# A change to a kernel

A Trainium2 kernel in raw Bass. Each change is traced through the code before it is run; then its result is given, and at the end why.

## The inputs

The reference program's inputs, by name, type and shape:

~~~text
x: float32 [64, 128, 512]
ctx_2048: float32 [64, 128, 512]
L0_attn_Wq: float32 [512, 512]
L0_attn_bq: float32 [512]
L0_attn_Wk: float32 [512, 512]
L0_attn_bk: float32 [512]
L0_attn_Wv: float32 [512, 512]
L0_attn_bv: float32 [512]
L0_attn_Wo: float32 [512, 512]
L0_attn_bo: float32 [512]
L0_xattn_Wi: float32 [1536, 16]
L0_xattn_bi: float32 [16]
L0_xattn_Wf: float32 [1536, 16]
L0_xattn_bf: float32 [16]
L0_xattn_ln_scale: float32 [512]
L0_ffn_select_weight: float32 [8, 512, 8]
L0_ffn_select_mean_diff: float32 [8, 512]
L0_ffn_imp_center: float32 [8]
L0_ffn_imp_slope: float32 [8]
L0_ffn_lora_update: float32 [8, 512, 8]
L0_ffn_lora_degen: float32 [8, 512, 8]
L0_ffn_bias_w: float32 [8, 512]
L0_ffn_debias_w: float32 [8, 512]
~~~

## The kernel

This version passes the check below. Parts that the changes do not touch are left out, as marked.

~~~python
from collections import namedtuple
from contextlib import ExitStack
import concourse.bass as bass
from concourse import mybir
ALU = mybir.AluOpType
ACT = mybir.ActivationFunctionType
AX_X = mybir.AxisListType.X
F32 = mybir.dt.float32
F32R = mybir.dt.float32r
BF16 = mybir.dt.bfloat16
P = 128
NT = 64
E = 512
CH = E // P
H = 16
D = E // H
HD = D + 1
G = 16
GW = 32 + H
NX = 8
NR = 8
NW = 2 * NX * NR + NX
NL = NX * NR + NX
# ... lines 24 to 30 stand in the diff
        self.k, self.regs, self.dma, self.u = k, regs, dma, u
    def older(self, n):
        return Tile(self.k - n, self.regs, self.dma, self.u)
    def parity(self):
        return self.k % 2
    def real(self):
        return self.regs is not None or 0 <= self.k < NT
    def index(self):
        return self.k if self.u is None else self.u * 2 + self.k
def upto(tile, back=0):
    if tile.regs is None:
        return min(max(tile.k + 1 - back, 0), NT)
    return tile.regs[tile.k + 1 - back]
def upto_quarter(tile, j):
    if tile.regs is None:
        return 4 * tile.k + j + 1
    return tile.regs[("quarter", 4 * tile.k + j + 1)]
def landed(tile, pieces):
    if tile.dma is None:
        return 16 * pieces * (tile.k // 2 + 1)
    return tile.dma[(pieces, tile.k // 2 + 1)]
def stored(tile):
    return 16 * tile.k if tile.dma is None else tile.dma[("out", tile.k)]
def bass_decoder(nc, x, ctx, wq, wk, wv, wo, bqkv, bo, rope, ident, mask_l, mask_r, head_rows,
                 w_gate, b_gate, ln_scale, w_expert, debias, degen, expert_rows, out):
    with ExitStack() as stack:
# ... lines 57 to 60 left out
        w_high = [sb(f"w{n}_high", [P, CH, E], F32R) for n in "qkvo"]
        w_low = [sb(f"w{n}_low", [P, CH, E], F32R) for n in "qkvo"]
        bias3 = sb("bias3", [P, 3 * E], BF16)
        bias_mid = sb("bias_mid", [1, 3 * E], BF16)
        ones_bf = sb("ones_bf", [P, P], BF16)
        ones_f = sb("ones_f", [P, P])
        bo_sb = sb("bo_sb", [P, E])
        id_sb = sb("id_sb", [P, P])
# ... lines 69 to 74 left out
        lns_sb = sb("lns_sb", [P, E])
        wx_sb = sb("wx_sb", [P, CH, NW])
        debias_sb = sb("debias_sb", [P, CH, NX])
        wx_prod = sb("wx_prod", [P, CH, NW])
        wx_shift = sb("wx_shift", [P, NW])
        degen_sb = sb("degen_sb", [NL, E])
        xrow_sb = sb("xrow_sb", [P, 3, NX])
        half_neg = sb("half_neg", [P, H])
        zeros = sb("zeros", [H, P])
        xb = [sb(f"xb{i}", [P, E]) for i in range(2)]
        xr = [sb(f"xr{i}", [P, E]) for i in range(2)]
        x_high = sb("x_high", [P, CH, P], F32R)
        x_low = sb("x_low", [P, CH, P], F32R)
        QT = sb("QT", [P, E])
        KT = sb("KT", [P, E])
        VT = sb("VT", [P, E])
        VG = sb("VG", [P, CH, P])
# ... lines 92 to 96 left out
        O_high = sb("O_high", [P, E], F32R)
        O_low = sb("O_low", [P, E], F32R)
        r1 = sb("r1", [P, E])
# ... lines 100 to 103 left out
        x1 = [sb(f"x1_{i}", [P, E]) for i in range(2)]
        cb = [sb(f"cb{i}", [P, E]) for i in range(2)]
# ... lines 106 to 120 left out
        Dx = [sb(f"Dx{i}", [P, 4, CH, P]) for i in range(2)]
# ... lines 122 to 127 left out
        sq = sb("sq", [P, H, D])
# ... lines 129 to 131 left out
        r2 = sb("r2", [P, E])
# ... lines 133 to 136 left out
        x2 = [sb(f"x2_{i}", [P, E]) for i in range(2)]
# ... lines 138 to 140 left out
        fz = sb("fz", [P, 2 * NX * NR])
        fz2 = sb("fz2", [P, NX, NR])
        f_sc = sb("f_sc", [P, NX])
        f_n1 = sb("f_n1", [P, NX])
        f_n2 = sb("f_n2", [P, NX])
        f_n3 = sb("f_n3", [P, NX])
        f_s = sb("f_s", [P, NX])
        f_u = sb("f_u", [P, NX])
        f_v = sb("f_v", [P, NX])
        f_e = sb("f_e", [P, NX])
        f_e1 = sb("f_e1", [P, NX])
        gate = sb("gate", [P, NX])
        g_max = sb("g_max", [P, 1])
        g_key = sb("g_key", [P, NX])
        g_kmax = sb("g_kmax", [P, 1])
        g_rest = [sb(f"g_rest{i}", [P, 1]) for i in range(2)]
        L = sb("L", [P, NL])
        LT = sb("LT", [NL, P])
        y3 = [sb(f"y3_{i}", [P, E]) for i in range(2)]
        st3 = sb("st3", [P, 6])
        mv3 = sb("mv3", [P, 2])
        ve3 = sb("ve3", [P, 1])
        rs3 = sb("rs3", [P, 1])
# ... lines 164 to 171 stand in the diff
            x1T_ps x1T_sb cT_ps cT_sb c1_ps c1_sb gate_ps gs_sb gabs_sb gexp_sb gln_sb logf_sb
            Fs_sb a_sb M_sb FM_sb aT_ps acol_sb QK_ps H_ps Hs_sb sq_sb
            hn0_sb hn1_sb hn2_sb hnn_sb hvar_sb hve_sb hrs_sb y1_sb y2_sb r2_sb
            st2_sb mv2_sb ve2_sb rs2_sb x2_sb rs2sq_sb
# ... lines 176 to 195 stand in the diff
            (xrow_sb[:], expert_rows.unsqueeze(0).broadcast_to([P, 3, NX])),
        ]
        CONST_IN = 16 * len(consts)
        def flat(t):
            return t[:].rearrange("p w v n -> p (w v n)")
        def chunks(t):
            return t[:].rearrange("p c n -> p (c n)")
        def edge(eng, t, *pairs):
            if t.regs is None:
                for semaphore, back in pairs:
                    eng.wait_ge(semaphore, upto(t, back))
        def steps(eng, step, stop=NT):
            for k in range(PEEL):
                step(Tile(k))
            with eng.Fori(PEEL // 2, stop // 2) as u:
                regs = {k: eng.snap(u * 2 + k) for k in range(-LAGS - 2, 3)}
                dma = {(n, k): eng.snap(u * (16 * n) + 16 * n * k) for n in (1, 4) for k in range(-1, 2)}
                dma |= {("out", k): eng.snap(u * 32 + 16 * k) for k in range(-LAGS, 2)}
                for k in range(2):
                    step(Tile(k, regs, dma, u))
            for k in range(stop, NT + LAGS):
                step(Tile(k))
        x_v = x.rearrange("b (u v w) e -> b w v u e", v=4, w=4)
# ... lines 219 to 226 stand in the diff
                    sp.dma_start(rows, x_v[t.index(), w]).then_inc(
                        s.x_in[t.parity()], 16)
            def load_res(t):
                sp.dma_start(xr[t.parity()][:], x[t.index()]).then_inc(s.r_in[t.parity()], 16)
            def load_ctx(t):
                sp.dma_start(cb[t.parity()][:], ctx[t.index()]).then_inc(s.c_in[t.parity()], 16)
            def store(t):
                sp.wait_ge(s.yo_sb, upto(t))
                sp.dma_start(out[t.index()], yo[:]).then_inc(s.y_out, 16)
            def spread_M(t):
                sp.wait_ge(s.M_sb, upto(t))
                edge(sp, t, (s.Dx_sb[3], 2))
                sp.dma_start(m_dram[t.parity()], M_row[:]).then_inc(s.m_out, 16)
                sp.wait_ge(s.m_out, stored(t.older(-1)))
# ... lines 241 to 251 stand in the diff
                if n2.real():
                    sp.wait_ge(s.xT_ps, upto(n2, 2))
                    load_x(n2)
                if n1.real():
                    sp.wait_ge(s.cT_ps, upto(n1, 2))
                    load_ctx(n1)
                    sp.wait_ge(s.r1_sb, upto(n1, 2))
                    load_res(n1)
                if f.real():
                    store(f)
                if c.real():
                    spread_M(c)
            steps(sp, step, NT - 2)
            sp.wait_ge(s.y_out, 16 * NT)
        @block.tensor
        def _(pe):
            mm = nc.tensor.matmul
            def transposes(dst, src):
                for c in range(CH):
                    last = nc.tensor.transpose(dst[:, c * P:(c + 1) * P], src[:, c * P:(c + 1) * P], id_sb[:])
                return last
            def bias(b, n):
                mm(bank[b][:], ones_bf[:], bias3[:, n * E:(n + 1) * E], start=True, stop=False)
            def product(b, high, low, n, first):
                for c in range(CH):
                    mm(bank[b][:], high[:, c, :], w_high[n][:, c, :], start=first and c == 0, stop=False)
                    mm(bank[b][:], high[:, c, :], w_low[n][:, c, :], start=False, stop=False)
                for c in range(CH):
                    last = mm(bank[b][:], low[:, c, :], w_high[n][:, c, :], start=False, stop=c == CH - 1)
                return last
            def p_xT(t):
                pe.wait_ge(s.x_in[t.parity()], landed(t, 4))
# ... lines 284 to 301 stand in the diff
            def p_VG(t):
                pe.wait_ge(s.VT_sb, upto(t))
                edge(pe, t, (s.QT_sb, 0), (s.fn1_sb, 4))
                transposes(bank[4], VT).then_inc(s.VG_ps, 1)
            def a_S(t):
                for j in range(4):
                    pe.wait_ge(s.C_sb[j], upto(t, 2))
                edge(pe, t, (s.QT_sb, 0), (s.KT_sb, 0), (s.Ohigh_sb, 1), (s.Olow_sb, 1))
                for w in range(4):
                    mm(quad[:, w, 0:P], pair_l[:], pair_r[:], start=True, stop=True, skip_group_check=True)
                for v in range(4):
                    for c in range(4):
                        cols = slice(v * P + 32 * c, v * P + 32 * c + 32)
                        for w in range(4):
                            rows = slice(32 * w, 32 * w + 32)
                            last = mm(quad[32 * c:32 * c + 32, w, 32 * v:32 * v + 32], QT[rows, cols], KT[rows, cols],
                                      start=False, stop=True, skip_group_check=True, tile_position=(32 * w, 32 * c))
                last.then_inc(s.S_ps, 1)
            def a_O(t):
                pe.wait_ge(s.pads_set, PADS)
                pe.wait_ge(s.PT_sb, upto(t))
                pe.wait_ge(s.VG_sb, upto(t))
                edge(pe, t, (s.sub_sb, 0), *[(s.C_sb[j], 2) for j in range(4)])
                for v in range(4):
                    for w in range(4):
                        for c in range(4):
                            rows = slice(32 * c, 32 * c + 32)
                            last = mm(quad[32 * w:32 * w + 32, c, 32 * v:32 * v + 32], VG[rows, v, 32 * w:32 * w + 32],
                                      PT[rows, w, v, :], start=True, stop=True, skip_group_check=True,
# ... lines 331 to 336 stand in the diff
                low = O_low[:].rearrange("p (c n) -> p c n", n=P)
                product(5, high, low, 3, True).then_inc(s.proj_ps, 1)
            def m_cT(t):
                pe.wait_ge(s.c_in[t.parity()], landed(t, 1))
                edge(pe, t, (s.xlow_sb, 0), (s.r1_sb, 1), (s.x1T_sb, 1))
                transposes(bank[5], cb[t.parity()]).then_inc(s.cT_ps, 1)
            def m_c1(t):
                edge(pe, t, (s.cT_sb, 0), (s.gs_sb, 0), (s.Hs_sb, 1))
                for c in range(CH):
                    last = mm(bank[7][:, c * P:(c + 1) * P], cT[t.parity()][:, c, :], center[:], start=True, stop=True)
                last.then_inc(s.c1_ps, 1)
            def m_x1T(t):
                pe.wait_ge(s.x1_sb, upto(t))
                edge(pe, t, (s.cT_sb, 0), (s.xlow_sb, -1), (s.r1_sb, 0))
                transposes(bank[5], x1[t.parity()]).then_inc(s.x1T_ps, 1)
            def m_gate(t):
                pe.wait_ge(s.x1T_sb, upto(t))
                edge(pe, t, (s.cT_sb, 0), (s.c1_sb, 1), (s.Hs_sb, 2))
                for n in range(CH):
                    mm(bank[7][0:GW, 0:P], wg_sb[:, 0, n, :], x1T[t.parity()][:, n, :], start=(n == 0), stop=False)
                for n in range(CH):
                    last = mm(bank[7][0:GW, 0:P], wg_ctx[:, n, :], cT[t.parity()][:, n, :], start=False,
                              stop=(n == CH - 1))
                last.then_inc(s.gate_ps, 1)
            def m_aT(t):
                pe.wait_ge(s.pads_set, PADS)
# ... lines 363 to 365 left out
                nc.tensor.transpose(bank[6][:, 0:H], a_row[:], id_sb[0:H, 0:H])
                nc.tensor.transpose(bank[6][:, H:2 * H], FM[:], id_sb[0:H, 0:H]).then_inc(s.aT_ps, 1)
            def m_QK(t):
                for j in range(3):
                    pe.wait_ge(s.Dm_sb[j], upto(t))
                edge(pe, t, (s.x1T_sb, 0), (s.cT_sb, 0), (s.sub_sb, -1), (s.Ohigh_sb, -1), (s.Olow_sb, -1))
                for n in range(CH):
                    for j in range(4):
                        rows = slice(32 * j, 32 * j + 32)
                        last = mm(quad[:, j, n * P:(n + 1) * P], cT[t.parity()][rows, n, :], x1T[t.parity()][rows, n, :],
                                  start=True, stop=True)
                last.then_inc(s.QK_ps, 1)
            def m_H(t):
                pe.wait_ge(s.LT_sb, upto(t, 3))
                for j in range(4):
                    pe.wait_ge(s.C_sb[j], upto(t))
                edge(pe, t, (s.c1_sb, 0), (s.acol_sb, 0), (s.y3_sb, 4), (s.x2T_sb, 2), (s.KT_sb, -2), (s.gs_sb, -1))
                for h in range(H):
                    last = mm(bank[6 + h // 8][:, (h % 8) * HD:(h % 8 + 1) * HD], Dx[t.parity()][:, h % 4, h // 4, :],
                              c1[:, h, :], start=True, stop=True)
                last.then_inc(s.H_ps, 1)
            def x_x2T(t):
                pe.wait_ge(s.x2_sb, upto(t))
                edge(pe, t, (s.Hs_sb, -1), (s.acol_sb, -2), (s.y3_sb, 2), (s.KT_sb, -3), (s.LT_sb, 2))
                transposes(bank[6], x2[t.parity()]).then_inc(s.x2T_ps, 1)
            def x_F(t):
                pe.wait_ge(s.x2T_sb, upto(t))
                pe.wait_ge(s.QT_sb, upto(t, -4))
                edge(pe, t, (s.VT_sb, -3), (s.VG_sb, -3))
                for c in range(CH):
                    last = mm(bank[4][:, 0:NW], x2T[:, c, :], wx_sb[:, c, :], start=(c == 0), stop=(c == CH - 1))
                last.then_inc(s.F_ps, 1)
            def x_LT(t):
                pe.wait_ge(s.L_sb, upto(t))
                pe.wait_ge(s.KT_sb, upto(t, -5))
                edge(pe, t, (s.Hs_sb, -2), (s.acol_sb, -3), (s.y3_sb, 1), (s.x2T_sb, -1))
                nc.tensor.transpose(bank[6][0:NL, 0:P], L[:], id_sb[:]).then_inc(s.LT_ps, 1)
            def x_Y(t):
# ... lines 404 to 420 stand in the diff
                    a_S(b)
                if d.real():
                    m_H(d)
                if b.real():
                    p_v(b)
                    m_cT(b)
                if c.real():
                    m_aT(c)
                    m_c1(c)
                if b.real():
                    p_VG(b)
                if g.real():
                    x_Y(g)
                if a.real():
                    p_xT(a)
# ... lines 436 to 455 left out
        def _(act):
            go = nc.scalar.activation
            def p_xT(t):
                act.wait_ge(s.xT_ps, upto(t))
                edge(act, t, (s.q_ps, 1), (s.k_ps, 1), (s.v_ps, 1))
                go(chunks(x_high), bank[5][:], ACT.Copy).then_inc(s.xhigh_sb, 1)
            def p_VG(t):
                act.wait_ge(s.VG_ps, upto(t))
                edge(act, t, (s.O_ps, 1))
                go(chunks(VG), bank[4][:], ACT.Copy).then_inc(s.VG_sb, 1)
            def a_exp(t):
                act.wait_ge(s.sub_sb, upto(t))
                edge(act, t, (s.sum_sb, 1), (s.PT_sb, 1))
                go(flat(ex), flat(ex), ACT.Exp).then_inc(s.ex_sb, 1)
            def a_O(t):
                act.wait_ge(s.O_ps, upto(t))
                edge(act, t, (s.proj_ps, 1))
                go(O_high[:].rearrange("p (g c n) -> p c g n", c=4, n=2),
                   quad[:, :, 0:P].rearrange("p c (g n) -> p c g n", n=2), ACT.Copy).then_inc(s.Ohigh_sb, 1)
            def m_cT(t):
                act.wait_ge(s.cT_ps, upto(t))
                edge(act, t, (s.c1_ps, 2), (s.gate_ps, 2), (s.QK_ps, 2))
                go(chunks(cT[t.parity()]), bank[5][:], ACT.Copy).then_inc(s.cT_sb, 1)
            def m_c1(t):
                act.wait_ge(s.c1_ps, upto(t))
                edge(act, t, (s.H_ps, 1))
                go(c1[:, :, 0:D], bank[7][:].rearrange("p (h d) -> p h d", d=D), ACT.Copy).then_inc(s.c1_sb, 1)
            def m_x1T(t):
                act.wait_ge(s.x1T_ps, upto(t))
                edge(act, t, (s.gate_ps, 2), (s.QK_ps, 2))
                go(chunks(x1T[t.parity()]), bank[5][:], ACT.Copy).then_inc(s.x1T_sb, 1)
            def m_gs(t):
                act.wait_ge(s.gate_ps, upto(t))
                edge(act, t, (s.gabs_sb, 1), (s.logf_sb, 1), (s.a_sb, 1))
                go(gs[:], bank[7][0:GW, 0:P], ACT.Identity, bias=bg_sb[:]).then_inc(s.gs_sb, 1)
            def m_softplus(t):
                act.wait_ge(s.gabs_sb, upto(t))
                go(g_exp[32:GW, :], g_abs[32:GW, :], ACT.Exp).then_inc(s.gexp_sb, 1)
                act.wait_ge(s.gexp_sb, upto(t))
                edge(act, t, (s.logf_sb, 1))
                go(g_ln[32:GW, :], g_exp[32:GW, :], ACT.Ln, bias=1.0).then_inc(s.gln_sb, 1)
            def m_acol(t):
                act.wait_ge(s.aT_ps, upto(t))
                edge(act, t, (s.hn0_sb, 2))
                go(a_col[t.parity()][:], bank[6][:, 0:H], ACT.Copy)
                go(eFM[t.parity()][:], bank[6][:, H:2 * H], ACT.Exp, scale=-1.0).then_inc(s.acol_sb, 1)
            def m_Dx(t, j):
# ... lines 503 to 506 left out
                for n in range(CH):
                    h = 4 * n + j
                    last = go(Dx[t.parity()][:, j, n, :], Mb[t.parity()][:, h, :], ACT.Exp,
                              bias=a_col[t.parity()][:, h:h + 1], scale=-1.0)
                last.then_inc(s.Dx_sb[j], 1)
            def m_Hs(t):
                act.wait_ge(s.H_ps, upto(t))
                edge(act, t, (s.hn1_sb, 1), (s.y1_sb, 1))
                for m in range(2):
                    last = go(Hs[:, 8 * m:8 * m + 8, :], bank[6 + m][:, 0:8 * HD].rearrange("p (h d) -> p h d", d=HD),
                              ACT.Copy)
                last.then_inc(s.Hs_sb, 1)
            def r_sq(t):
                act.wait_ge(s.Hs_sb, upto(t))
                edge(act, t, (s.hvar_sb, 1))
                go(sq[:], Hs[:, :, 0:D], ACT.Square).then_inc(s.sq_sb, 1)
            def x_x2T(t):
                act.wait_ge(s.x2T_ps, upto(t))
                edge(act, t, (s.F_ps, 1))
                go(chunks(x2T), bank[6][:], ACT.Copy).then_inc(s.x2T_sb, 1)
            def x_exp(t):
                act.wait_ge(s.fv_sb, upto(t))
                edge(act, t, (s.fe1_sb, 1))
                go(f_e[:], f_v[:], ACT.Exp, scale=-1.0).then_inc(s.fe_sb, 1)
            def x_LT(t):
                act.wait_ge(s.LT_ps, upto(t))
# ... lines 533 to 549 stand in the diff
                    x_exp(f)
                if b.real():
                    m_cT(b)
                if c.real():
# ... lines 554 to 560 stand in the diff
                if c.real():
                    m_c1(c)
                    m_Dx(c, 2)
                    m_Dx(c, 0)
                    m_Dx(c, 1)
                if e.real():
                    x_x2T(e)
                if c.real():
                    m_Dx(c, 3)
                if b.real():
                    m_x1T(b)
                    m_gs(b)
                    m_softplus(b)
                if f.real():
                    x_LT(f)
# ... lines 576 to 581 left out
        def _(pool):
            tt = nc.gpsimd.tensor_tensor
            def p_xres(t):
                pool.wait_ge(s.r_in[t.parity()], landed(t, 1))
                pool.wait_ge(s.r1_sb, upto(t, 2))
                tt(xr[t.parity()][:], xr[t.parity()][:], bo_sb[:], ALU.add).then_inc(s.xres_sb, 1)
            def a_scale(t):
                pool.wait_ge(s.rec_sb, upto(t))
                tt(ex[:], ex[:], w_rec[:].unsqueeze(3).broadcast_to([P, 4, 4, 32]), ALU.mult).then_inc(s.exn_sb, 1)
            def m_mask(t, j):
                pool.wait_ge(s.pads_set, PADS)
                pool.wait_ge(s.Dx_sb[j], upto(t))
                nc.gpsimd.affine_select(Dx[t.parity()][:, j], Dx[t.parity()][:, j], compare_op=ALU.is_ge, fill=0.0, base=0,
                                        pattern=[[0, CH], [1, P]],
                                        channel_multiplier=-1).then_inc(s.Dm_sb[j], 1)
            def r_pow(t):
                pool.wait_ge(s.hve_sb, upto(t))
                edge(pool, t, (s.y1_sb, 1))
                tt(h_rs[:], h_ve[:], half_neg[:], ALU.pow).then_inc(s.hrs_sb, 1)
            def r_y2(t):
                pool.wait_ge(s.y1_sb, upto(t))
                tt(r2[:], r2[:], lns_sb[:], ALU.mult).then_inc(s.y2_sb, 1)
            def r_r2(t):
                pool.wait_ge(s.y2_sb, upto(t))
                edge(pool, t, (s.x1_sb, 0))
                tt(r2[:], r2[:], x1[t.parity()][:], ALU.add).then_inc(s.r2_sb, 1)
            def rsqrt(t, ve, rs, ve_sem, rs_sem, used):
# ... lines 609 to 623 stand in the diff
                    p_xres(a)
                if c.real():
                    m_mask(c, 0)
                    m_mask(c, 1)
                if d.real():
                    r_r2(d)
                if b.real():
                    rsqrt(b, ve1, rs1, s.ve1_sb, s.rs1_sb, s.x1_sb)
                if c.real():
                    m_mask(c, 3)
                if a.real():
                    a_scale(a)
                if d.real():
                    rsqrt(d, ve2, rs2, s.ve2_sb, s.rs2_sb, s.x2_sb)
                if c.real():
# ... lines 639 to 647 left out
        def _(dve):
            tt = nc.vector.tensor_tensor
            ts = nc.vector.tensor_scalar
            stt = nc.vector.scalar_tensor_tensor
            red = nc.vector.tensor_reduce
            def turn(dst, b):
                return nc.vector.transpose(dst[:].rearrange("p (g h n) -> p h g n", h=H, n=2), bank[b][:])
            def p_QT(t):
                dve.wait_ge(s.q_ps, upto(t))
                edge(dve, t, (s.S_ps, 1))
                turn(QT, 4).then_inc(s.QT_sb, 1)
# ... lines 659 to 666 left out
            def p_low(t):
                dve.wait_ge(s.xhigh_sb, upto(t))
                edge(dve, t, (s.q_ps, 1), (s.k_ps, 1), (s.v_ps, 1))
                tt(chunks(x_low), bank[5][:], chunks(x_high), ALU.subtract).then_inc(s.xlow_sb, 1)
# ... lines 671 to 674 left out
            def a_sub(t):
                dve.wait_ge(s.max_sb, upto(t))
                edge(dve, t, (s.PT_sb, 1))
                tt(ex[:], scores, neg_max[:].unsqueeze(3).broadcast_to([P, 4, 4, 32]), ALU.add).then_inc(s.sub_sb, 1)
# ... lines 679 to 689 left out
            def a_low(t):
                dve.wait_ge(s.Ohigh_sb, upto(t))
                edge(dve, t, (s.proj_ps, 1))
                tt(O_low[:].rearrange("p (g c n) -> p c g n", c=4, n=2),
                   quad[:, :, 0:P].rearrange("p c (g n) -> p c g n", n=2),
                   O_high[:].rearrange("p (g c n) -> p c g n", c=4, n=2), ALU.subtract).then_inc(s.Olow_sb, 1)
            def norm_stats(t, r, st, mv, ve, st_sem, mv_sem, ve_sem):
                edge(dve, t, (ve_sem, 1))
                nc.vector.bn_stats(st[:], r[:]).then_inc(st_sem, 1)
                dve.wait_ge(s.pads_set, PADS)
# ... lines 700 to 702 left out
                ts(ve[:], mv[:, 1:2], LN_EPS, None, ALU.add).then_inc(ve_sem, 1)
            def a_r1(t):
                dve.wait_ge(s.proj_ps, upto(t))
                dve.wait_ge(s.xres_sb, upto(t))
                tt(r1[:], bank[5][:], xr[t.parity()][:], ALU.add).then_inc(s.r1_sb, 1)
# ... lines 708 to 711 left out
            def a_x1(t):
                dve.wait_ge(s.rs1_sb, upto(t))
                edge(dve, t, (s.r2_sb, 2), (s.x1T_ps, 2))
                ts(x1[t.parity()][:], r1[:], mv1[:, 0:1], rs1[:], ALU.subtract, ALU.mult).then_inc(s.x1_sb, 1)
            def m_abs(t):
                dve.wait_ge(s.gs_sb, upto(t))
                edge(dve, t, (s.gexp_sb, 1))
                stt(out=g_abs[32:GW, :], in0=gs[32:GW, :], scalar=-1.0, in1=gs[32:GW, :], op0=ALU.mult,
                    op1=ALU.min).then_inc(s.gabs_sb, 1)
            def m_scan(t):
                dve.wait_ge(s.gln_sb, upto(t))
                stt(out=log_f[:], in0=gs[32:GW, :], scalar=0.0, in1=g_ln[32:GW, :], op0=ALU.min,
                    op1=ALU.subtract).then_inc(s.logf_sb, 1)
# ... lines 725 to 729 left out
                tt(a_row[:], gs[0:H, :], Fs[:], ALU.subtract).then_inc(s.a_sb, 1)
                dve.wait_ge(s.a_sb, upto(t))
                if t.regs is not None or t.k >= 1:
# ... lines 733 to 736 left out
                tt(FM[:], Fs[:], M_row[:], ALU.add).then_inc(s.FM_sb, 1)
            def m_C(t, j):
                dve.wait_ge(s.QK_ps, upto(t))
                dve.wait_ge(s.Dm_sb[j], upto(t))
                stt(out=Dx[t.parity()][:, j], in0=quad[:, j, :].rearrange("p (c n) -> p c n", n=P),
                    scalar=float(D) ** -0.5, in1=Dx[t.parity()][:, j], op0=ALU.mult, op1=ALU.mult).then_inc(s.C_sb[j], 1)
            def r_norm(t):
                dve.wait_ge(s.Hs_sb, upto(t))
                dve.wait_ge(s.acol_sb, upto(t))
                stt(out=h_n0[:], in0=Hs[:, :, D], scalar=-1.0, in1=eFM[t.parity()][:], op0=ALU.mult,
                    op1=ALU.max).then_inc(s.hn0_sb, 1)
                dve.wait_ge(s.hn0_sb, upto(t))
                tt(h_n1[:], Hs[:, :, D], h_n0[:], ALU.max).then_inc(s.hn1_sb, 1)
                dve.wait_ge(s.hn1_sb, upto(t))
                ts(h_n2[:], h_n1[:], ML_EPS, 1e18, ALU.add, ALU.min).then_inc(s.hn2_sb, 1)
                dve.wait_ge(s.hn2_sb, upto(t))
                stt(out=h_nn[:], in0=h_n2[:], scalar=ML_EPS, in1=h_n2[:], op0=ALU.mult, op1=ALU.mult).then_inc(s.hnn_sb, 1)
            def r_var(t):
# ... lines 755 to 759 left out
                stt(out=h_ve[:], in0=h_var[:], scalar=1.0 / D, in1=h_nn[:], op0=ALU.mult, op1=ALU.add).then_inc(s.hve_sb, 1)
            def r_y(t):
                dve.wait_ge(s.hrs_sb, upto(t))
                dve.wait_ge(s.x2_sb, upto(t, 1))
                tt(r2[:].rearrange("p (h d) -> p h d", d=D), Hs[:, :, 0:D],
                   h_rs[:].unsqueeze(2).broadcast_to([P, H, D]), ALU.mult).then_inc(s.y1_sb, 1)
# ... lines 766 to 769 left out
            def r_x2(t):
                dve.wait_ge(s.rs2_sb, upto(t))
                tt(rs2sq[:], rs2[:], rs2[:], ALU.mult).then_inc(s.rs2sq_sb, 1)
                dve.wait_ge(s.y3_sb, upto(t, 2))
                edge(dve, t, (s.x2T_ps, 2))
                ts(x2[t.parity()][:], r2[:], mv2[:, 0:1], rs2[:], ALU.subtract, ALU.mult)
                dve.wait_ge(s.rs2sq_sb, upto(t))
                ts(x2sq[t.parity()][:], mv2[:, 1:2], rs2sq[:], float(E), ALU.mult, ALU.mult).then_inc(s.x2_sb, 1)
            nw = NX * NR
            def x_shift(t):
                dve.wait_ge(s.F_ps, upto(t))
                edge(dve, t, (s.L_sb, 1), (s.fn2_sb, 1))
                tt(fz[:], bank[4][:, 0:2 * nw], wx_shift[:, 0:2 * nw], ALU.subtract).then_inc(s.fz_sb, 1)
                stt(out=f_n1[:], in0=bank[4][:, 2 * nw:NW], scalar=-2.0, in1=wx_shift[:, 2 * nw:NW],
                    op0=ALU.mult, op1=ALU.add).then_inc(s.fn1_sb, 1)
            def x_choose(t):
                dve.wait_ge(s.fz_sb, upto(t))
                tt(fz2[:], fz[:, 0:nw].rearrange("p (n r) -> p n r", r=NR),
                   fz[:, 0:nw].rearrange("p (n r) -> p n r", r=NR), ALU.mult).then_inc(s.fz2_sb, 1)
                dve.wait_ge(s.fn1_sb, upto(t))
                dve.wait_ge(s.x2_sb, upto(t))
                ts(f_n2[:], f_n1[:], x2sq[t.parity()][:], None, ALU.add).then_inc(s.fn2_sb, 1)
# ... lines 792 to 796 left out
                tt(f_s[:], f_sc[:], f_n3[:], ALU.mult).then_inc(s.fs_sb, 1)
                dve.wait_ge(s.fs_sb, upto(t))
                tt(f_u[:], f_s[:], xrow_sb[:, 0, :], ALU.subtract).then_inc(s.fu_sb, 1)
                dve.wait_ge(s.fu_sb, upto(t))
                edge(dve, t, (s.fe_sb, 1))
                tt(f_v[:], f_u[:], xrow_sb[:, 1, :], ALU.mult).then_inc(s.fv_sb, 1)
            def x_gate(t):
                dve.wait_ge(s.fe_sb, upto(t))
                ts(f_e1[:], f_e[:], 1.0, None, ALU.add).then_inc(s.fe1_sb, 1)
# ... lines 806 to 810 left out
                stt(out=g_key[:], in0=gate[:], scalar=g_max[:], in1=xrow_sb[:, 2, :], op0=ALU.is_equal,
                    op1=ALU.mult).then_inc(s.gkey_sb, 1)
                edge(dve, t, (s.y3_sb, 2))
                ts(g_rest[t.parity()][:], g_max[:], -1.0, 2.0, ALU.mult, ALU.add)
# ... lines 815 to 818 left out
                ts(L[:, nw:NL], g_key[:], g_kmax[:], g_max[:], ALU.is_equal, ALU.mult).then_inc(s.oh_sb, 1)
                dve.wait_ge(s.oh_sb, upto(t))
                tt(L[:, 0:nw].rearrange("p (n r) -> p n r", r=NR),
                   fz[:, nw:2 * nw].rearrange("p (n r) -> p n r", r=NR),
                   L[:, nw:NL].unsqueeze(2).broadcast_to([P, NX, NR]), ALU.mult).then_inc(s.L_sb, 1)
            def x_y3(t):
                dve.wait_ge(s.Y_ps, upto(t))
                dve.wait_ge(s.x2_sb, upto(t))
                edge(dve, t, (s.yo_sb, 2))
                stt(out=y3[t.parity()][:], in0=x2[t.parity()][:], scalar=g_rest[t.parity()][:], in1=bank[6][:],
                    op0=ALU.mult, op1=ALU.add).then_inc(s.y3_sb, 1)
            def x_stats(t):
                dve.wait_ge(s.y3_sb, upto(t))
                edge(dve, t, (s.rs3_sb, 1))
                norm_stats(t, y3[t.parity()], st3, mv3, ve3, s.st3_sb, s.mv3_sb, s.ve3_sb)
            def x_yo(t):
                dve.wait_ge(s.rs3_sb, upto(t))
                dve.wait_ge(s.y_out, stored(t))
                ts(yo[:], y3[t.parity()][:], mv3[:, 0:1], rs3[:], ALU.subtract, ALU.mult).then_inc(s.yo_sb, 1)
# ... lines 838 to 844 stand in the diff
            dve.wait_ge(s.center_set, 3)
            for n in range(2):
                row = slice(32 * n, 32 * n + 1)
                nc.vector.memset(pair_l[row, :].rearrange("p (g n) -> p g n", n=2)[:, :, n], 1.0).then_inc(s.center_set, 1)
                last = nc.vector.memset(pair_r[row, :].rearrange("p (g n) -> p g n", n=2)[:, :, 1 - n], -1e30)
# ... lines 850 to 864 stand in the diff
                tt(bias_rest[n], bias_in[n], bias3[0:1, cols], ALU.subtract).then_inc(s.bias_step, 1)
                dve.wait_ge(s.bias_step, 5 * n + 2)
                nc.vector.tensor_copy(bias_mid[:, cols], bias_rest[n]).then_inc(s.bias_step, 1)
# ... lines 868 to 894 stand in the diff
                if f.real():
                    x_choose(f)
                if b.real():
                    a_sum(b)
                    a_rec(b)
                if d.real():
                    r_norm(d)
                if b.real():
                    p_VT(b)
                    a_PT(b)
                if d.real():
# ... lines 906 to 912 stand in the diff
                if g.real():
                    x_stats(g)
                if b.real():
                    a_low(b)
                if d.real():
                    r_y(d)
                if f.real():
                    x_gate(f)
                if a.real():
                    p_QT(a)
                if b.real():
                    a_r1(b)
                    a_stats(b)
                    a_x1(b)
                if a.real():
                    p_KT(a)
                if c.real():
                    for j in (1, 3, 0, 2):
                        m_C(c, j)
                if g.real():
                    x_yo(g)
                if e.real():
                    x_shift(e)
                if b.real():
                    m_abs(b)
                if d.real():
# ... lines 939 to 944 stand in the diff
    import numpy as np
    import concourse.bacc as bacc
    from concourse.bass_utils import run_bass_kernel_spmd as run
    i = {n: np.ascontiguousarray(a) for n, a in inputs.items()}
    pair = np.arange(E).reshape(H, D // 2, 2).transpose(0, 2, 1).reshape(E)
    token = np.arange(P) % 32 * 4 + np.arange(P) // 32
    inv = (1.0 / 10000.0 ** (np.arange(0, D, 2, dtype=np.float32) / np.float32(D))).astype(np.float32)
    freq = (token.astype(np.float32)[:, None] * inv).astype(np.float32).astype(np.float64)
    cos, sin = np.cos(freq), np.sin(freq)
    cos2, sin2 = np.concatenate([cos, cos], 1), np.concatenate([-sin, sin], 1)
    scale = D ** -0.5
    rope = np.stack([cos2 * scale, sin2 * scale, cos2, sin2], 1).astype(np.float32)
    row_i, col_i = np.arange(P) % 8, np.arange(4 * P) % 8
    mask_l, mask_r = np.zeros((P, P)), np.zeros((P, 4 * P))
# ... lines 959 to 965 left out
    def flat(a):
        return a.transpose(1, 0, 2).reshape(E, NX * NR)
# ... lines 968 to 971 left out
    arrays = {
# ... lines 973 to 975 left out
        "bqkv": np.concatenate([i["L0_attn_bq"][pair], i["L0_attn_bk"][pair], i["L0_attn_bv"]])[None],
        "bo": i["L0_attn_bo"][None],
        "rope": rope, "ident": np.eye(P, dtype=np.float32),
# ... lines 979 to 985 left out
        "degen": np.concatenate([i["L0_ffn_lora_degen"].transpose(0, 2, 1).reshape(NX * NR, E),
                                 i["L0_ffn_bias_w"]]),
        "expert_rows": np.stack([i["L0_ffn_imp_center"], i["L0_ffn_imp_slope"],
                                 np.arange(NX, 0, -1, dtype=np.float32)]),
# ... lines 990 to 996 left out
    out = nc.dram_tensor("out_dram", (NT, P, E), F32, kind="ExternalOutput").ap()
    bass_decoder(nc, out=out, **args)
    return run(nc, [ins], core_ids=[0]).results[0]["out_dram"]
~~~

## The check

Each version is built for the chip and then run in the instruction-level simulator with its race detector on. The run must end, and the outputs must be finite and agree with the reference within bounds. A version can fail by a data race, a semaphore race, a deadlock, NaN or inf, wrong values, a read of memory that it has not written, or a refusal by the build. The simulator fills memory that was never written with NaN and refuses most reads of bytes that still belong to an earlier tile.

## Change 1, to the kernel above

~~~diff
--- before.py
+++ after.py
@@ -24,7 +24,7 @@
 LN_EPS = 1e-5
 ML_EPS = 1e-6
 LAGS = 6
-PADS = 7
+PADS = 6
 PEEL = 10
 class Tile:
     def __init__(self, k, regs=None, dma=None, u=None):
@@ -164,8 +164,8 @@
         yo = sb("yo", [P, E])
         quad = stack.enter_context(nc.psum_tensor("quad", [P, 4, 512], F32))
         bank = {i: stack.enter_context(nc.psum_tensor(f"bank{i}", [P, 512], F32)) for i in range(4, 8)}
-        once = """const_in w_in bias_step prod_set shift_ps scale_set
-            shift_set pads_set high_set low_set center_set""".split()
+        once = """const_in first_in bias_step prod_set shift_ps scale_set ones_set
+            shift_set pads_set high_set low_set low_o_set center_set""".split()
         each = """xT_ps xhigh_sb xlow_sb q_ps k_ps v_ps QT_sb KT_sb VT_sb VG_ps VG_sb xres_sb
             S_ps max_sb sub_sb ex_sb sum_sb rec_sb exn_sb PT_sb
             O_ps Ohigh_sb Olow_sb proj_ps r1_sb st1_sb mv1_sb ve1_sb rs1_sb x1_sb
@@ -176,20 +176,22 @@
             x2T_ps x2T_sb F_ps fz_sb fz2_sb fn1_sb fn2_sb fn3_sb fs_sb fu_sb fv_sb fe_sb fe1_sb
             gate_sb gmax_sb gkey_sb gkmax_sb oh_sb L_sb LT_ps LT_sb Y_ps y3_sb st3_sb mv3_sb
             ve3_sb rs3_sb yo_sb""".split()
-        four = "Dx_sb Dm_sb C_sb".split()
+        four = "Dx_sb Dm_sb C_sb w_in".split()
         two = "x_in c_in r_in mb_in".split()
         semaphores = {n: sem(n) for n in once + each + ["y_out", "m_out"]}
         semaphores |= {n: [sem(f"{n}{j}") for j in range(4)] for n in four}
         semaphores |= {n: [sem(f"{n}{j}") for j in range(2)] for n in two}
         s = namedtuple("Semaphores", semaphores)(**semaphores)
-        w_in = [[Dx[0][:, i].rearrange("p c n -> p (c n)") for i in range(CH)],
+        staged = [[Dx[0][:, i].rearrange("p c n -> p (c n)") for i in range(CH)],
                 [Dx[1][:, i].rearrange("p c n -> p (c n)") for i in range(CH)],
                 [Mb[0][:, 4 * c:4 * c + 4, :].rearrange("p g n -> p (g n)") for c in range(CH)],
                 [Mb[1][:, 4 * c:4 * c + 4, :].rearrange("p g n -> p (g n)") for c in range(CH)]]
         bias_in = [t[0:1, :] for t in (y3[0], y3[1], yo)]
         bias_rest = [t[0:1, :] for t in (x1[0], x1[1], x2[0])]
+        first = [(id_sb[:], ident), *[(bias_in[n], bqkv[:, n * E:(n + 1) * E]) for n in range(3)]]
+        FIRST_IN = 16 * len(first)
         consts = [
-            *[(bias_in[n], bqkv[:, n * E:(n + 1) * E]) for n in range(3)], (bo_sb[:], bo.broadcast_to([P, E])), (id_sb[:], ident),
+            (bo_sb[:], bo.broadcast_to([P, E])),
             (wg_sb[:], w_gate.rearrange("(m c p) n -> p m c n", p=P, c=CH)), (bg_sb[:], b_gate),
             (lns_sb[:], ln_scale.broadcast_to([P, E])), (wx_sb[:], w_expert.rearrange("(c p) n -> p c n", p=P)),
             (debias_sb[:], debias.rearrange("(c p) n -> p c n", p=P)), (degen_sb[:], degen),
@@ -219,8 +221,6 @@
         block = stack.enter_context(nc.Block())
         @block.sync
         def _(sp):
-            for dst, src in consts:
-                sp.dma_start(dst, src).then_inc(s.const_in, 16)
             def load_x(t):
                 for w in range(4):
                     rows = xb[t.parity()][32 * w:32 * w + 32, :]
@@ -241,11 +241,15 @@
                 sp.dma_start(Mb[t.parity()][:], m_dram[t.parity()].unsqueeze(0).broadcast_to([P, H, P])).then_inc(
                     s.mb_in[t.parity()], 16)
             load_x(Tile(0))
-            load_res(Tile(0))
-            load_ctx(Tile(0))
+            for dst, src in first:
+                sp.dma_start(dst, src).then_inc(s.first_in, 16)
             for n, w in enumerate((wq, wk, wv, wo)):
                 for c in range(CH):
-                    sp.dma_start(w_in[n][c], w[c * P:(c + 1) * P]).then_inc(s.w_in, 16)
+                    sp.dma_start(staged[n][c], w[c * P:(c + 1) * P]).then_inc(s.w_in[n], 16)
+            load_ctx(Tile(0))
+            for dst, src in consts:
+                sp.dma_start(dst, src).then_inc(s.const_in, 16)
+            load_res(Tile(0))
             load_x(Tile(1))
             def step(a):
                 n2, n1, c, f = a.older(-2), a.older(-1), a.older(1), a.older(6)
@@ -284,18 +288,28 @@
                 edge(pe, t, (s.cT_sb, 1), (s.r1_sb, 2), (s.x1T_sb, 2))
                 transposes(bank[5], xb[t.parity()]).then_inc(s.xT_ps, 1)
             def p_q(t):
-                if t.k == 0 and t.regs is None:
-                    pe.wait_ge(s.low_set, 4)
+                if t.regs is None:
+                    pe.wait_ge(s.low_set, 1)
+                    pe.wait_ge(s.bias_step, 5)
+                    pe.wait_ge(s.ones_set, 1)
                 pe.wait_ge(s.xlow_sb, upto(t))
                 edge(pe, t, (s.xhigh_sb, 0), (s.VT_sb, 1), (s.VG_sb, 1), (s.fn1_sb, 5))
                 bias(4, 0)
                 product(4, x_high, x_low, 0, False).then_inc(s.q_ps, 1)
             def p_k(t):
+                if t.regs is None:
+                    pe.wait_ge(s.low_set, 2)
+                    pe.wait_ge(s.bias_step, 10)
                 pe.wait_ge(s.x2T_sb, upto(t, 4))
                 edge(pe, t, (s.xhigh_sb, 0), (s.xlow_sb, 0), (s.Hs_sb, 3), (s.acol_sb, 2), (s.y3_sb, 6), (s.LT_sb, 6))
                 bias(6, 1)
                 product(6, x_high, x_low, 1, False).then_inc(s.k_ps, 1)
             def p_v(t):
+                if t.regs is None:
+                    pe.wait_ge(s.low_set, 3)
+                    pe.wait_ge(s.bias_step, 15)
+                    if t.k > 0:
+                        pe.wait_ge(s.shift_set, 1)
                 edge(pe, t, (s.xhigh_sb, 0), (s.xlow_sb, 0), (s.VG_sb, 1), (s.QT_sb, 0), (s.fn1_sb, 4))
                 bias(4, 2)
                 product(4, x_high, x_low, 2, False).then_inc(s.v_ps, 1)
@@ -331,6 +345,8 @@
                                       tile_position=(32 * c, 32 * w))
                 last.then_inc(s.O_ps, 1)
             def a_proj(t):
+                if t.regs is None:
+                    pe.wait_ge(s.low_o_set, 1)
                 pe.wait_ge(s.Olow_sb, upto(t))
                 edge(pe, t, (s.Ohigh_sb, 0), (s.cT_sb, 0), (s.xlow_sb, -1), (s.x1T_sb, 1))
                 high = O_high[:].rearrange("p (c n) -> p c n", n=P)
@@ -404,17 +420,22 @@
                 pe.wait_ge(s.acol_sb, upto(t, -4))
                 edge(pe, t, (s.LT_sb, 0), (s.Hs_sb, -3), (s.x2T_sb, -1), (s.KT_sb, -5))
                 mm(bank[6][:], LT[:], degen_sb[:], start=True, stop=True).then_inc(s.Y_ps, 1)
-            pe.wait_ge(s.const_in, CONST_IN)
-            pe.wait_ge(s.prod_set, 3)
-            pe.wait_ge(s.pads_set, PADS)
-            for c in range(CH):
-                last = mm(bank[4][:, 0:NW], ones_f[:], wx_prod[:, c, :], start=(c == 0), stop=(c == CH - 1))
-            last.then_inc(s.shift_ps, 1)
-            pe.wait_ge(s.shift_set, 1)
-            pe.wait_ge(s.bias_step, 15)
-            pe.wait_ge(s.center_set, 11)
+            pe.wait_ge(s.first_in, FIRST_IN)
+            def shift():
+                pe.wait_ge(s.prod_set, 3)
+                pe.wait_ge(s.QT_sb, 2)
+                pe.wait_ge(s.VG_sb, 1)
+                for c in range(CH):
+                    last = mm(bank[4][:, 0:NW], ones_f[:], wx_prod[:, c, :], start=(c == 0), stop=(c == CH - 1))
+                last.then_inc(s.shift_ps, 1)
             def step(a):
                 b, c, d, e, f, g = [a.older(n) for n in range(1, 7)]
+                if a.regs is None and a.k == 1:
+                    pe.wait_ge(s.const_in, CONST_IN)
+                    pe.wait_ge(s.pads_set, PADS)
+                    pe.wait_ge(s.center_set, 11)
+                if a.regs is None and a.k == 2:
+                    shift()
                 if c.real():
                     m_gate(c)
                 if b.real():
@@ -533,17 +554,21 @@
                 edge(act, t, (s.Y_ps, 1))
                 go(LT[:], bank[6][0:NL, 0:P], ACT.Copy).then_inc(s.LT_sb, 1)
             nc.scalar.preload_act_table_set("natural_log_exp_and_others")
-            act.wait_ge(s.const_in, CONST_IN)
-            act.wait_ge(s.w_in, 16 * 4 * CH)
-            act.wait_ge(s.scale_set, 1)
+            act.wait_ge(s.scale_set, 2)
             for n in range(4):
+                act.wait_ge(s.w_in[n], 16 * CH)
                 for c in range(CH):
-                    last = go(w_high[n][:, c, :], w_in[n][c], ACT.Copy)
+                    last = go(w_high[n][:, c, :], staged[n][c], ACT.Copy)
                 last.then_inc(s.high_set, 1)
-            act.wait_ge(s.low_set, 4)
-            act.wait_ge(s.pads_set, PADS)
+                if n == 0:
+                    p_xT(Tile(0))
             def step(a):
                 b, c, d, e, f = [a.older(n) for n in range(1, 6)]
+                if a.regs is None and a.k == 1:
+                    act.wait_ge(s.const_in, CONST_IN)
+                    act.wait_ge(s.pads_set, PADS)
+                    act.wait_ge(s.low_set, 3)
+                    act.wait_ge(s.low_o_set, 1)
                 if d.real():
                     r_sq(d)
                 if f.real():
@@ -554,7 +579,7 @@
                     m_acol(c)
                 if b.real():
                     p_VG(b)
-                if a.real():
+                if a.real() and not (a.regs is None and a.k == 0):
                     p_xT(a)
                 if b.real():
                     a_O(b)
@@ -609,15 +634,16 @@
                 pool.wait_ge(ve_sem, upto(t))
                 edge(pool, t, (used, 1))
                 tt(rs[:], ve[:], half_neg[:, 0:1], ALU.pow).then_inc(rs_sem, 1)
-            pool.wait_ge(s.const_in, CONST_IN)
             nc.gpsimd.memset(half_neg[:], -0.5).then_inc(s.pads_set, 1)
             nc.gpsimd.memset(c1[:], 1.0).then_inc(s.pads_set, 1)
+            pool.wait_ge(s.const_in, CONST_IN)
             tt(wg_ctx[:], wg_sb[:, 1], wg_sb[:, 2], ALU.add).then_inc(s.pads_set, 1)
             pool.wait_ge(s.pads_set, PADS)
             pool.wait_ge(s.high_set, 4)
+            pool.wait_ge(s.w_in[3], 16 * CH)
             for c in range(CH):
-                last = tt(w_low[3][:, c, :], w_in[3][c], w_high[3][:, c, :], ALU.subtract)
-            last.then_inc(s.low_set, 1)
+                last = tt(w_low[3][:, c, :], staged[3][c], w_high[3][:, c, :], ALU.subtract)
+            last.then_inc(s.low_o_set, 1)
             def step(a):
                 b, c, d, e, f = [a.older(n) for n in range(1, 6)]
                 if a.real():
@@ -838,7 +864,7 @@
             nc.vector.memset(bias3[:], 0.0)
             nc.vector.memset(zeros[:], 0.0).then_inc(s.pads_set, 1)
             nc.vector.memset(ones_f[:], 1.0).then_inc(s.pads_set, 1)
-            nc.vector.memset(ones_bf[:], 1.0).then_inc(s.pads_set, 1)
+            nc.vector.memset(ones_bf[:], 1.0).then_inc(s.ones_set, 1)
             nc.vector.memset(pair_l[:], 0.0).then_inc(s.center_set, 1)
             nc.vector.memset(pair_r[:], 0.0).then_inc(s.center_set, 1)
             nc.vector.memset(center[:], 0.0).then_inc(s.center_set, 1)
@@ -850,15 +876,12 @@
                 last.then_inc(s.center_set, 1)
             for i in range(4):
                 nc.vector.memset(center[32 * i:32 * i + 32, 32 * i:32 * i + 32], -1.0 / D).then_inc(s.center_set, 1)
-            dve.wait_ge(s.const_in, CONST_IN)
+            dve.wait_ge(s.first_in, FIRST_IN)
             dve.wait_ge(s.center_set, 11)
             tt(center[:], center[:], id_sb[:], ALU.add).then_inc(s.pads_set, 1)
-            dve.wait_ge(s.w_in, 16 * 4 * CH)
-            for c in range(CH):
-                ts(w_in[0][c], w_in[0][c], float(D) ** -0.5, None, ALU.mult)
             ts(bias_in[0], bias_in[0], float(D) ** -0.5, None, ALU.mult).then_inc(s.scale_set, 1)
             dve.wait_ge(s.scale_set, 1)
-            for n in range(3):
+            def split_bias(n):
                 cols = slice(n * E, (n + 1) * E)
                 nc.vector.tensor_copy(bias3[0:1, cols], bias_in[n]).then_inc(s.bias_step, 1)
                 dve.wait_ge(s.bias_step, 5 * n + 1)
@@ -868,27 +891,46 @@
                 nc.vector.tensor_copy(bias3[32:33, cols], bias_rest[n]).then_inc(s.bias_step, 1)
                 dve.wait_ge(s.bias_step, 5 * n + 3)
                 tt(bias3[64:65, cols], bias_rest[n], bias_mid[:, cols], ALU.subtract).then_inc(s.bias_step, 1)
+            def split_weight(n):
+                dve.wait_ge(s.high_set, n + 1)
+                dve.wait_ge(s.w_in[n], 16 * CH)
+                for c in range(CH):
+                    last = tt(w_low[n][:, c, :], staged[n][c], w_high[n][:, c, :], ALU.subtract)
+                last.then_inc(s.low_set, 1)
+            dve.wait_ge(s.w_in[0], 16 * CH)
             for c in range(CH):
-                middle = wx_sb[:, c, 2 * nw:NW]
-                tt(wx_prod[:, c, 0:nw].rearrange("p (n r) -> p n r", r=NR),
-                   wx_sb[:, c, 0:nw].rearrange("p (n r) -> p n r", r=NR),
-                   middle.unsqueeze(2).broadcast_to([P, NX, NR]), ALU.mult)
-                last = tt(wx_prod[:, c, nw:2 * nw].rearrange("p (n r) -> p n r", r=NR),
-                          wx_sb[:, c, nw:2 * nw].rearrange("p (n r) -> p n r", r=NR),
-                          debias_sb[:, c, :].unsqueeze(2).broadcast_to([P, NX, NR]), ALU.mult)
-            last.then_inc(s.prod_set, 1)
-            tt(wx_prod[:, :, 2 * nw:NW], wx_sb[:, :, 2 * nw:NW], wx_sb[:, :, 2 * nw:NW],
-               ALU.mult).then_inc(s.prod_set, 2)
-            dve.wait_ge(s.shift_ps, 1)
-            nc.vector.tensor_copy(wx_shift[:], bank[4][:, 0:NW]).then_inc(s.shift_set, 1)
-            dve.wait_ge(s.shift_set, 1)
-            for n in range(3):
-                dve.wait_ge(s.high_set, n + 1)
+                last = ts(staged[0][c], staged[0][c], float(D) ** -0.5, None, ALU.mult)
+            last.then_inc(s.scale_set, 1)
+            split_bias(0)
+            split_weight(0)
+            p_low(Tile(0))
+            split_bias(1)
+            split_weight(1)
+            split_bias(2)
+            split_weight(2)
+            def products():
+                dve.wait_ge(s.const_in, CONST_IN)
+                dve.wait_ge(s.pads_set, PADS)
                 for c in range(CH):
-                    last = tt(w_low[n][:, c, :], w_in[n][c], w_high[n][:, c, :], ALU.subtract)
-                last.then_inc(s.low_set, 1)
+                    middle = wx_sb[:, c, 2 * nw:NW]
+                    tt(wx_prod[:, c, 0:nw].rearrange("p (n r) -> p n r", r=NR),
+                       wx_sb[:, c, 0:nw].rearrange("p (n r) -> p n r", r=NR),
+                       middle.unsqueeze(2).broadcast_to([P, NX, NR]), ALU.mult)
+                    last = tt(wx_prod[:, c, nw:2 * nw].rearrange("p (n r) -> p n r", r=NR),
+                              wx_sb[:, c, nw:2 * nw].rearrange("p (n r) -> p n r", r=NR),
+                              debias_sb[:, c, :].unsqueeze(2).broadcast_to([P, NX, NR]), ALU.mult)
+                last.then_inc(s.prod_set, 1)
+                tt(wx_prod[:, :, 2 * nw:NW], wx_sb[:, :, 2 * nw:NW], wx_sb[:, :, 2 * nw:NW],
+                   ALU.mult).then_inc(s.prod_set, 2)
+            def keep_shift():
+                dve.wait_ge(s.shift_ps, 1)
+                nc.vector.tensor_copy(wx_shift[:], bank[4][:, 0:NW]).then_inc(s.shift_set, 1)
             def step(a):
                 b, c, d, e, f, g = [a.older(n) for n in range(1, 7)]
+                if a.regs is None and a.k == 2:
+                    keep_shift()
+                if a.regs is None and a.k == 4:
+                    dve.wait_ge(s.shift_set, 1)
                 if b.real():
                     a_max(b)
                     a_sub(b)
@@ -906,7 +948,7 @@
                     r_var(d)
                 if g.real():
                     x_y3(g)
-                if a.real():
+                if a.real() and not (a.regs is None and a.k == 0):
                     p_low(a)
                 if e.real():
                     r_x2(e)
@@ -939,6 +981,8 @@
                     r_stats(d)
                 if b.real():
                     m_scan(b)
+                if a.regs is None and a.k == 0:
+                    products()
             steps(dve, step)
 def kernel(**inputs):
     import ml_dtypes
~~~

### Trace

1. Hunks in order.
 - `PADS` goes from 7 to 6.
 - Semaphores: `first_in`, `ones_set`, `low_o_set` are new, and `w_in` becomes four.
 - Staging: `w_in` buffers are renamed `staged`; `ident` and the three bias rows move to `first`.
 - SP: loads are reordered.
 - PE: `p_q`, `p_k`, `p_v`, `a_proj` get waits in peeled tiles; the `wx_shift` matmuls (bank 4) move to step 2; const waits move to step 1.
 - ACT: per-weight waits, early `p_xT(Tile(0))`, const waits at step 1.
 - Pool: memsets precede the const wait, and `w_low[3]` signals `low_o_set`.
 - DVE: `ones_bf` signals `ones_set`; the prologue is split per weight; `p_low(Tile(0))` is early; `products()` ends step 0; `keep_shift()` opens step 2.

2. Does `PADS` match? DVE gives `zeros`, `ones_f` and the `center` add, which is 3. Pool gives `half_neg`, `c1`, `wg_ctx`, which is 3. The sum is 6, and every pads wait uses the full count. Only `ones_bf` left, and `p_q` waits `ones_set` 1 for it.

3. Semaphore budget: 13 in `once`, 96 in `each`, 16 in `four`, 8 in `two`, 2 more: 135. The Trainium skill's overview gives 256 per core.

4. DMA counts. `first` has 4 entries, so `FIRST_IN` is 64. `consts` has 8 entries, so `CONST_IN` is 128. Each `w_in[n]` gets 4 x 16 = 64, and the waits ask for `16 * CH` = 64. All are waited at full total, which the skill's DMA page requires before data counts as landed. No SP wait stands before these loads, so all get issued.

5. Does the weight chain order the in-place scaling? DVE waits `w_in[0]`, scales `staged[0]`, and its last `ts` brings `scale_set` to 2. ACT waits `scale_set` 2 before copying, then raises `high_set` to 1. DVE `split_weight(0)` waits `high_set` 1, so its read follows its own write through ACT. For n = 1, 2 the waits are `high_set` 2, 3 and `w_in[n]`. `low_set` now comes only from DVE, 1 to 3 in queue order, so partial waits are unambiguous; Pool's increment, which could have met them early, sits on `low_o_set`.

6. Bias rows. `ts(bias_in[0]...)` makes `scale_set` 1, which is waited before `split_bias(0)`. Its five increments end at 5, and PE waits 5, 10, 15 for columns of n = 0, 1, 2. When PE reads columns 0..511, DVE writes 512 and up: disjoint. The earlier `memset(bias3[:])` is on the same strict FIFO DVE queue, ahead of the memsets that raise `center_set` to 11, and DVE waits for that 11 before `split_bias(0)`. `bias_rest` and `bias_in` live in x1, x2, y3 and yo, later overwritten by DVE alone.

7. Can the prologue lock? PE `p_xT(0)` needs `first_in` and `x_in[0]`. ACT copies w_high[0], then waits `xT_ps` 1 in `p_xT(Tile(0))`. DVE finishes `split_weight(0)` and `p_low(Tile(0))` waits `xhigh_sb` 1. PE `p_q(0)` waits `low_set` 1, `bias_step` 5, `xlow_sb` 1, all raised without PE beyond the transpose. ACT goes on to n = 1..3, DVE to `low_set` 3. Nothing circular. Both engines skip the tile 0 call inside step 0, so `xhigh_sb` and `xlow_sb` count one each.

8. Are staging buffers reused too soon? Dx[0] and Dx[1] are rewritten by ACT `m_Dx` in steps 2 and 3, after ACT's step 1 waits on `low_set` 3 and `low_o_set` 1. Mb[0] and Mb[1] are rewritten by DMA after `M_sb`. `m_scan(0)` waits `gln_sb` 1, which ACT makes in step 1 behind the same waits. Pool's read of `staged[3]` (Mb[1]) is thus ordered before the DMA write.

9. Constants on each engine. At step 0 PE reads `id_sb` (`first_in`), `ones_bf`, `bias3` and weights. `pair_l`, `center`, `wg_sb` come in after the step 1 waits. ACT reads `bg_sb` first in `m_gs(0)`, step 1. Pool waits `CONST_IN` before `wg_ctx` and `bo_sb`. DVE reads `wx_sb` in `products()` after `CONST_IN`, and `xrow_sb` later. `a_proj` waits `low_o_set` for w_low[3]. `c1` is memset by Pool and first written by ACT in step 2, behind the pads wait.

10. Is bank 4 free when `shift()` writes it? PE step 1 does `p_v(0)`, then `p_VG(0)` (after `VT_sb` 1). `p_q(1)` must also be in step 1, since `a_S(1)` in step 2 waits `QT_sb` 2 with only `m_gate(0)` between it and `shift()`. `p_q(1)` waits `VG_sb` 1. `shift()` waits `QT_sb` 2 and `VG_sb` 1, so DVE and ACT have finished reading. Its inputs are covered: `wx_prod` by `prod_set` 3 (1 + 2), `ones_f` by pads.

11. Is the result read before being overwritten? `keep_shift()` waits `shift_ps` 1, copies, raises `shift_set`. The next bank 4 write is `p_v(1)`, which in a peeled tile with k > 0 waits `shift_set` 1. `x_F` comes steps later. No bank collision opens. `x_shift(0)` runs at DVE step 4 behind `shift_set` 1.

12. Does that exchange lock? `shift()` needs `p_QT(1)`, which in DVE step 1 precedes `m_abs(0)`, the first op needing `m_gate(0)` of PE step 2. `prod_set` comes from DVE step 0. DVE then reaches `keep_shift()` after `m_scan(0)`, which needs `m_gate(0)` and ACT step 1. PE issues `m_gate(0)` after `shift()` and before blocking at `p_v(1)`; ACT `p_xT(1)` needs only `v_ps` 1. DVE arrives and frees `p_v(1)`. The PE tail (lines 436 to 455) is left out, but DVE step 2 needs `S_ps` 2 at `a_max(1)`, after `a_S(1)`, so the unchanged PE tail of step 1 cannot depend on DVE step 2.

13. `products()` waits pads, which needs Pool's `wg_ctx`; Pool needs only `const_in` there. Pool then waits `high_set` 4, raised by ACT's prologue. ACT's step 1 wait on `low_o_set` is met by Pool before its steps. Loop tiles skip the new waits, and every one-time semaphore has been waited by tile 9; a middle trip and the tail (k = 64 up, where `a` is not real) call the same functions with met conditions.

14. Weighing: no fault was found in counts, staging reuse, bank 4 or progress. The riskiest new access is the bank 4 matmul in `shift()` between `p_q(1)` and `p_v(1)`. It is closed by `pe.wait_ge(s.QT_sb, 2)`, `pe.wait_ge(s.VG_sb, 1)` and the `shift_set` wait in `p_v`. The forecast is a pass, with residual doubt over the left-out step tails.

Verdict before the run: it passes the check (chance of passing: 88 in 100).

### Result

The version passed the check. It also gave the right result on a Trainium2 chip.

## Why change 1 passed

A near version deadlocked:

~~~text
DeadlockException: Deadlock detected!
simulate(): machine quiescent with 6 timeline(s) still parked — deadlock:
  Core 0: DVE waits for ACT, ACT waits for PE, PE waits for DVE.
  The program has branches, so an instruction said to be still to come may never run.
  Core 0: DVE is stuck at I-6186 (EventSemaphore, just before kernel.py:745): gs_sb (Sem150) is 0 and must be >= 1. ACT I-4756 (Activation, kernel.py:511) would add 1, but comes 2 instructions after I-4754, where ACT is stuck; 11 more instructions would add to it.
[cut]
~~~

From that version to this one:

~~~diff
--- before.py
+++ after.py
@@ -982,5 +982,5 @@
                 if b.real():
                     m_scan(b)
-                if a.regs is None and a.k == 1:
+                if a.regs is None and a.k == 0:
                     products()
             steps(dve, step)
~~~

The weak spot is the placement of `products()` on the DVE queue. At step 2 PE runs `shift()` before `m_gate(c)`, and `shift()` begins with `pe.wait_ge(s.prod_set, 3)`. Only `products()` raises `prod_set`, by 1 and then 2. `m_gate(0)` raises `gate_ps`; ACT waits for it in `m_gs(0)` at step 1 and then raises `gs_sb`. DVE waits for `gs_sb` in `m_abs(0)`, also at step 1.

The passing version calls `products()` under `if a.regs is None and a.k == 0:`, so `prod_set` is 3 before DVE reaches `m_abs(0)`. PE passes that wait and issues `m_gate(0)`, and the chain moves on.

The near version tests `a.k == 1`. `products()` then stands at the end of step 1, behind `m_abs(0)`. DVE waits for ACT, ACT for PE, and PE for `prod_set` from DVE. The message gives this ring: DVE at I-6186 needs `gs_sb` at 1 and finds 0, while ACT is stuck at I-4754, two instructions before the I-4756 that would add 1. ACT's wait is likely the one on `gate_ps`, and PE's likely the one on `prod_set`; the printed part names neither.

The deciding rule comes from the code and the message: a one-time producer must stand on its queue before any wait that depends on its consumer.

The trace in hindsight. The forecast was right. Step 12 decided it: it places `prod_set` in DVE step 0, ahead of `m_abs(0)`, and notes that PE issues `m_gate(0)` after `shift()`.

One statement in it is false: "ACT `p_xT(1)` needs only `v_ps` 1". The code waits for `xT_ps` 2 and, through `edge`, for `q_ps`, `k_ps` and `v_ps` at 1.

Step 10's place for `p_q(1)` and step 12's account of PE's step 1 tail and of `a_max` are inferences over left-out lines. The pass shows that the step tails do not deadlock, which settles the doubt left in step 14.

To carry over. When one-time setup work moves into pipelined steps across several in-order queues, check that the producer stands before the first wait on its own queue that depends on anything the consumer's queue issues after consuming it.
